# A change to a kernel

A Trainium2 kernel in raw Bass. Each change is traced through the code before it is run; then its result is given, and at the end why.

## The inputs

From the reference program:

~~~python
kernel_name = 'mk_gnn_ffn_d1_gnn_r32_8a2679'
~~~

The reference program's inputs, by name, type and shape:

~~~text
x: float32 [3125, 256]
src: int32 [53125]
dst: int32 [53125]
L0_gnn_W: float32 [256, 256]
L0_ffn_router_w: float32 [8, 256]
L0_ffn_w1: float32 [8, 256, 256]
L0_ffn_b1: float32 [8, 256]
L0_ffn_w2: float32 [8, 256, 256]
L0_ffn_b2: float32 [8, 256]
~~~

## The kernel

This version passes the check below. Parts that the changes do not touch are left out, as marked.

~~~python
import concourse.bass as bass
from concourse import mybir
from contextlib import ExitStack
F32 = mybir.dt.float32
F16 = mybir.dt.float16
I32 = mybir.dt.int32
U32 = mybir.dt.uint32
ALU = mybir.AluOpType
ACT = mybir.ActivationFunctionType
AXX = mybir.AxisListType.X
P = 128
def gnn_moe(nc, x, src, dst, W, router_w, w1, b1, w2, b2, out):
    N, D = x.shape
    E = src.shape[0]
    NE = router_w.shape[0]
    KD = D // P
    NT = -(-N // P)
    NP = NT * P
    FULL = N // P
    TAIL = N - FULL * P
    GROUP = 4
    GPT = P // GROUP
    NG = NT * GPT
    NH = -(-NG // P)
    WIN = P
    COLS = GROUP * NT
    SETW = 4
    SPT = GPT // SETW
    SD = SETW * GROUP
    STEP = 16
    STEPS = GPT // STEP
    SPS = STEP // SETW
    NS = NT * SPT
    BT = 5
    NB = NT // BT
    EC = 104
    DL = 64
    DH = 2 * NT
    DB = 16
    DR = 4
    EQ = 4
    NCH = EC * EQ
    EP = NCH * P
    TAB = EP + 4 * P
    PADNODE = NP
    PADVAL = float(PADNODE * NP + PADNODE)
    MAXR = -(-EP // WIN)
    EPS = 1e-5
    CONSTS = 14
    assert NT % BT == 0 and NB % 2 == 1 and EP >= E and KD == 2 and NT * P == NP
    ctx = ExitStack()
    with ctx:
        def sb(name, shape, dt):
            return ctx.enter_context(nc.sbuf_tensor(name, shape, dt))
        def sem(name):
            return ctx.enter_context(nc.semaphore(name))
        X = sb("X", [P, NT, D], F32)
        identf = sb("identf", [P, P], F32)
        identh = sb("identh", [P, P], F16)
        WT = sb("WT", [P, KD, D], F32)
# ... lines 61 to 87 left out
        ARENA = 57600
        arena = sb("arena", [P, ARENA], F16)
        AT = arena[:, 0:2 * NT * BT * P].rearrange("p (t a c) -> p t a c", t=2 * BT, a=NT)
        o = 2 * NT * BT * P
        H = arena[:, o:o + 2 * NT * D].rearrange("p (s t d) -> p s t d", s=2, t=NT)
        o += 2 * NT * D
        CNT = arena[:, o:o + 2 * NT * P].rearrange("p (s c) -> p s c", s=2)
# ... lines 95 to 98 left out
        XR = 8
        RB = 3
        YR = 6
        HB = 3
        GT = 8
        REG = NP + P
        ROW = 2 * D + 8
        MT = (2 * N - NE) // P + NE
        assert MT % GT == 0 and MT // GT <= 7
        NGR = MT // GT
        MUL = BT * NE
        taken = [0]
        def half(cols):
            taken[0] += cols
            return arena[:, taken[0] - cols:taken[0]]
# ... lines 114 to 121 left out
        MOE = 2 * max(taken[0], 2 * NT * 2 * D)
        wrows = sb("wrows", [P, NH, WIN], F32)
        SECOND = 43600
        second = sb("second", [P, SECOND // 2], F16)
# ... lines 126 to 169 left out
        winI = late(P, [NG], I32)
        lowwI = late(P, [NG], I32)
        keywI = late(P, [NG], I32)
        keyf = late(P, [NG], F32)
        low2 = late(P, [NG, 2], F16)
        key2 = late(P, [NG, 2], F16)
# ... lines 176 to 238 left out
        gbase = sb("gbase", [P, NG], F32)
# ... lines 240 to 248 left out
        bank = [ctx.enter_context(nc.psum_tensor(f"bank{i}", [P, 512], F32)) for i in range(8)]
        xs = nc.dram_tensor("dispatched_rows", [NE * REG + P, ROW // 2], I32, kind="Internal").ap()
        ybuf = nc.dram_tensor("expert_rows", [2 * NP, D], F32, kind="Internal").ap()
        edge_table = nc.dram_tensor("edge_table", [TAB, 1], F32, kind="Internal").ap()
# ... lines 253 to 292 left out
        s_p = sem("pool_chain")
        s_idx = sem("window_starts_ready")
        s_wg = sem("windows_gathered")
        s_wt = sem("windows_in_psum")
        s_key = sem("window_keys_ready")
        s_hot = sem("onehots_ready")
        s_cnt = sem("counts_in_psum")
        s_cc = sem("counts_copied")
        s_at = [sem("even_tiles_transposed"), sem("odd_tiles_transposed")]
        s_turn = sem("tile_transposes_begun")
        s_ag = sem("aggregates_in_psum")
        s_aa = sem("aggregates_added")
        s_window = sem("window_starts_seen")
        s_round_end = sem("round_done")
        s_vr = sem("vector_chain_in_rounds")
        s_stat = sem("tile_statistics_done")
        s_disp = [sem(f"chunks_dispatched_{u}") for u in range(RB)]
# ... lines 310 to 325 left out
        s_ew = sem("expert_weights_loaded")
# ... lines 327 to 330 left out
        s_espread = sem("powers_of_two_in_psum")
        s_es = sem("powers_of_two_copied")
        s_whi = sem("first_weight_parts_ready")
        s_wlo = sem("second_weight_parts_ready")
        s_ct = sem("expert_counts_in_psum")
        s_list = sem("tile_list_ready")
        s_tail = sem("row_ends_known")
        s_zero = sem("row_ends_cleared")
        s_scal = sem("tile_scales_ready")
        s_hid = sem("hidden_in_psum")
        s_gelu = sem("hidden_ready")
        s_hhi = sem("first_hidden_parts_ready")
        s_hlo = sem("second_hidden_parts_ready")
        s_y = sem("expert_outputs_in_psum")
        s_yd = sem("expert_outputs_scaled")
        s_idx2 = sem("return_rows_known")
        s_planes = [sem(f"expert_rows_loaded_{c}") for c in range(NB)]
        s_fin = sem("outputs_ready")
        s_out = sem("outputs_written")
        block = ctx.enter_context(nc.Block())
        DCUT = (4, 7, 12)
        HR = 5
        CB = 4
        AR = 5
        AF = 4
        PER = ((NT + 1) // 2, NT // 2)
        AGR = NB * NT
        AB = NT // BT
        CF = SPT
        assert AB == BT == 5 and SPT == 8 and STEPS == 2
        SHIFT = BT + 1
        AFTER_SET = {1: 0, 3: 1, 5: 2, 7: 3}
        XUP = float(1 << 11)
        LAG = 2
        TABS = 13
        EXPO1 = float(127 + 15 + 126)
        HI = (range(0), range(0, 4), range(4, 8), range(8, 12), range(12, 2 * NE))
        LO = (range(0), range(0), range(0, 3), range(3, 6), range(6, 10))
        ZEROS = NE + 1 + -(-2 * (NP - N) // P)
        EXPO = float(127 + 15 + 126 - (D.bit_length() - 1))
        def expert_values(engine, tensor, g, top):
            return nc.values_load_multi_w_load_instructions(
                tensor[0:1, g * GT:(g + 1) * GT], engines=(engine,), min_val=0, max_val=top,
                skip_runtime_bounds_check_because="the list of tiles is clamped where it is made")[1]
        def half_slot(q):
            return bank[4 + q % 4][:, 0:D]
        def row_slot(q):
            return bank[q][:, 0:D]
        def turn_slot(c, q):
            return bank[q][:, c % 2 * D:(c % 2 + 1) * D]
        def logit_slot(c):
            return bank[7 - 2 * (c % 2)][:, c * MUL:(c + 1) * MUL]
        def feat_slot(q):
            return bank[q][:, D:2 * D]
        def feature_loop(eng, rows, features):
            AHEAD = 2
            for q in range(AHEAD):
                rows(0, q)
            with eng.Fori(0, NT // 5 - 1) as i:
                for q in range(5):
                    n = q + AHEAD
                    rows(i + n // 5 if n >= 5 else i, n % 5)
                    features(i, q)
            for q in range(5):
                if q + AHEAD < 5:
                    rows(NT // 5 - 1, q + AHEAD)
                features(NT // 5 - 1, q)
        def chunk_at(t):
            return ((t - SHIFT) // BT, (t - SHIFT) % BT) if t >= SHIFT else None
        def transposed(t):
            return 16 * (t // 2) + 16
        def load_notes(eng, j, row):
            eng.dma_start(infos[:, j, :], xs[bass.ds(row, P), D:D + 2].bitcast(F32)).then_inc(s_inf[j // GT], 16)
        @block.sync
        def _(sp):
# ... lines 406 to 421 left out
            sp.dma_start(X[0:cut, FULL, :], x[FULL * P:FULL * P + cut, :]).then_inc(s_x, 16)
            sp.dma_start(X[cut:TAIL, FULL, :], x[FULL * P + cut:N, :]).then_inc(s_x, 16)
            sp.wait_ge(s_val, 1)
            sp.wait_ge(s_const, 1)
            tab = edge_table.rearrange("n o -> (n o)")
            sp.dma_start(tab[0:EP].rearrange("(p c) -> p c", c=EQ * P), eval_[:]).then_inc(s_table, 16)
            sp.dma_start(tab[EP:TAB].rearrange("(p c) -> p c", p=1), padrow[:]).then_inc(s_table, 16)
            for o, dram in enumerate((w1, w2)):
                for e in range(NE):
                    sp.dma_start(wpass[:, e, o, :].rearrange("p (k c) -> p k c", k=KD),
                                 dram[e, :, :].rearrange("(k p) c -> p k c", p=P)).then_inc(s_wpass, 16)
            sp.wait_ge(s_rounds, 1)
            R = sp.value_load(roundsI[0:1, 0:1], min_val=1, max_val=MAXR)
            with sp.Fori(0, R) as r:
                for t in range(NT):
                    sp.wait_ge(s_cc, r * NS + (t + 1) * SPT + CB)
                    sp.sem_inc(s_turn, 1)
                    sp.wait_ge(s_ag, r * AGR + (max(t // BT - 1, 0) * NT + 1))
                    sp.sem_inc(s_turn, 1)
                    sp.dma_start_transpose(AT[:, t % (2 * BT), :, :], CNT[:, t % 2, :]).then_inc(s_at[t % 2], 16)
            sp.wait_ge(s_cnt, R * NS + CF)
            def load_expert(e):
                for o, dram in enumerate((w1, w2)):
                    sp.dma_start(wf[:, bass.ds(e, 1), o, :].rearrange("p a (k c) -> p (a k) c", k=KD),
                                 dram[bass.ds(e, 1), :, :].rearrange("a (k p) c -> p (a k) c", p=P)).then_inc(s_ew, 16)
            load_expert(0)
            with sp.Fori(1, NE) as e:
                load_expert(e)
            sp.wait_ge(s_tabs, TABS)
            sp.dma_start(b2rep[:].rearrange("p e d -> p (e d)"),
                         b2.rearrange("e d -> (e d)").unsqueeze(0).to_broadcast([P, NE * D])).then_inc(s_b2, 16)
            sp.dma_start(xs[NE * REG:NE * REG + P, :], zrow[:]).then_inc(s_zero, 16)
            for a in range(2 * N, 2 * NP, P):
                n = min(P, 2 * NP - a)
                sp.dma_start(ybuf[a:a + n, :], zrow[0:n, 0:D].bitcast(F32)).then_inc(s_zero, 16)
            sp.wait_ge(s_tail, 1)
            ends = nc.values_load_multi_w_load_instructions(
                tailI[0:1, :], engines=(mybir.EngineType.SP,), min_val=0, max_val=NE * REG,
                skip_runtime_bounds_check_because="an expert has at most as many rows as there are nodes")[1]
            for end in ends:
                sp.dma_start(xs[bass.ds(end, P), :], zrow[:]).then_inc(s_zero, 16)
            sp.wait_ge(s_zero, 16 * ZEROS)
            for u in range(RB):
                sp.wait_ge(s_disp[u], 16 * 2 * BT * len(range(u, NB, RB)))
            sp.wait_ge(s_list, 1)
            def load_rows(j, row):
                u = j % XR
                if j >= XR:
                    sp.wait_ge(s_hid, j - XR + 1)
                sp.dma_start_transpose(xts[:, u, :, :], xs[bass.ds(row, P), 0:D].bitcast(F16)).then_inc(s_xt[u], 16)
# ... lines 472 to 495 left out
        def _(pool):
# ... lines 497 to 500 left out
            pool.memset(X[:, FULL, :], 0.0).then_inc(s_pad, 1)
            pool.sem_inc(s_hadd, HR)
            n = [0]
            def const(ins):
                n[0] += 1
                ins.then_inc(s_const, 1)
            def iota(tile, pattern, mult):
                const(pool.iota(tile, pattern=pattern, base=0, channel_multiplier=mult,
                                allow_small_or_imprecise_dtypes=True))
            const(pool.memset(padrow[:], PADVAL))
            const(pool.memset(identf[:], 0.0))
            pool.wait_ge(s_const, n[0])
            const(pool.affine_select(out=identf[:], in_=identf[:], compare_op=ALU.not_equal, fill=1.0,
                                     base=0, pattern=[[-1, P]], channel_multiplier=1))
            const(pool.memset(ones[:], 1.0))
            const(pool.memset(bmax[:], 0.0))
            const(pool.memset(zerosh[:], 0.0))
            iota(iotaf[:], [[1, P]], 0)
            iota(thrg[:], [[P, NH]], 1)
            iota(kwin[:], [[WIN, MAXR]], 0)
            iota(keytabf[:], [[1, NT], [NT, GROUP]], 0)
            iota(gbase[:], [[COLS, NG]], 0)
            pool.wait_ge(s_const, n[0])
            const(pool.tensor_copy(identh[:], identf[:]))
            const(pool.tensor_copy(iotah[:], iotaf[:]))
            const(pool.tensor_copy(keytab[:], keytabf[:]))
# ... lines 527 to 537 left out
            def gather_windows():
                for h in range(NH):
                    n = min(P, NG - h * P)
                    pool.indirect_dma_start(wrows[0:n, h, :], None, edge_table,
                                            bass.IndirectOffsetOnAxis(startI[0:n, h:h + 1], 0)).then_inc(s_wg, 16)
            pool.wait_ge(s_idx, 1)
            gather_windows()
            with pool.Fori(0, NT // 5) as i:
# ... lines 546 to 550 left out
            R = pool.value_load(roundsI[0:1, 0:1], min_val=1, max_val=MAXR)
            with pool.Fori(0, R) as r:
                pool.wait_ge(s_idx, r + 2)
                pool.wait_ge(s_wt, r + 1)
                pool.sem_inc(s_window, 1)
                gather_windows()
            pool.wait_ge(s_wg, R * (16 * NH) + 16 * NH)
            pool.wait_ge(s_aa, R * AGR + AF)
            pool.sem_inc(s_window, 1)
            pool.memset(done[:], 0.0).then_inc(s_round_end, 1)
            k = [0]
            def table(ins):
                k[0] += 1
                ins.then_inc(s_tabs, 1)
            def count_up(tile, pattern, mult, base=0):
                table(pool.iota(tile, pattern=pattern, base=base, channel_multiplier=mult,
                                allow_small_or_imprecise_dtypes=True))
# ... lines 568 to 606 left out
        def _(act):
# ... lines 608 to 641 left out
            def copy_rows(i, q):
                act.wait_ge(s_tr, i * 5 + (q + 1 + HR))
                act.activation(xT[:, q, :, :], row_slot(q).rearrange("p (k n) -> p k n", k=KD),
                               ACT.Copy).then_inc(s_xT, 1)
            def copy_features(i, q):
                t = i * 5 + q
                act.wait_ge(s_rs, 1)
                act.wait_ge(s_h, t + 1)
                act.activation(H[:, 0, bass.ds(t, 1), :].rearrange("p o d -> p (o d)"), feat_slot(q),
                               ACT.Copy, scale=rsup[:, bass.ds(t, 1)])
                act.wait_ge(s_rs, 1)
                act.wait_ge(s_hadd, t + 1)
                act.activation(hself[:, q, :], feat_slot(q), ACT.Copy, scale=rs2[:, bass.ds(t, 1)]).then_inc(s_hself, 1)
            feature_loop(act, copy_rows, copy_features)
            def copy_counts(r, t):
                act.wait_ge(s_at[t % 2], r * (16 * PER[t % 2]) + transposed(t))
                for g in range(SPT):
                    act.wait_ge(s_cnt, r * NS + (t * SPT + g + 1 + CF))
                    act.activation(CNT[:, t % 2, :].rearrange("p (a d) -> p a d", a=NT)[:, :, g * SD:(g + 1) * SD],
                                   bank[g % CB][:, 0:NT * SD].rearrange("p (a d) -> p a d", a=NT),
                                   ACT.Copy).then_inc(s_cc, 1)
            act.wait_ge(s_rounds, 1)
            R = act.value_load(roundsI[0:1, 0:1], min_val=1, max_val=MAXR)
# ... lines 665 to 669 left out
            def copy_turned(c):
                for q in range(BT):
                    t = c * BT + q
                    act.wait_ge(s_tr2, t + 1)
                    if c >= 2:
                        act.wait_ge(s_lg, c - 1)
                    act.activation(turned[c % 2][:, q, :, :], turn_slot(c, q).rearrange("p (k n) -> p k n", k=KD),
                                   ACT.Copy).then_inc(s_xT2, 1)
            def first_rows(c):
                if c >= RB:
                    act.wait_ge(s_disp[c % RB], 16 * 2 * BT * (c // RB))
                for q in range(BT):
                    t = c * BT + q
                    act.activation(rows16[:, c % RB, q, 0:D], xn2[:, t % (2 * BT), :], ACT.Copy,
                                   scale=XUP).then_inc(s_xhi, 1)
            def exponentials(c):
                act.wait_ge(s_ex, c + 1)
                act.activation(probs[:], logits[:], ACT.Exp).then_inc(s_exd, 1)
            def first_parts(c):
                for n in HI[c]:
                    x, o = n // 2, n % 2
                    act.wait_ge(s_es, 1)
                    act.wait_ge(s_ew, 16 * 2 * NE)
                    act.activation(wparts[:, x, o, 0, :], wf[:, x, o, :], ACT.Copy,
                                   scale=spread[:, 0, x + o * NE:x + o * NE + 1]).then_inc(s_whi, 1)
# ... lines 695 to 731 left out
        def _(dve):
            dve.sem_inc(s_hc, HR)
            dve.sem_inc(s_aa, AF)
            count = [0]
            def link(ins):
                count[0] += 1
                ins.then_inc(s_v, 1)
                dve.wait_ge(s_v, count[0])
            dve.wait_ge(s_edges, 96)
            dve.tensor_copy(fdst[:], edst[:])
            link(dve.tensor_copy(fsrc[:], esrc[:]))
            dve.scalar_tensor_tensor(eval_[:], fdst[:], float(NP), fsrc[:], ALU.mult, ALU.add).then_inc(s_val, 1)
            dve.wait_ge(s_val, 1)
            dve.tensor_reduce(chmax[:], eval_[:].rearrange("p (q e) -> p q e", q=EQ), AXX, ALU.max).then_inc(s_val, 1)
            L = EQ * P - 1
            link(dve.tensor_tensor(wide[0:EC, 0:L], fdst[:, 0:L], fdst[:, 1:L + 1], ALU.is_gt))
            link(dve.tensor_reduce(unsorted[:], wide[0:EC, 0:L], AXX, ALU.add))
            dve.wait_ge(s_row, 1)
            link(dve.tensor_copy(rowm[:].rearrange("o (p q) -> o q p", q=EQ),
                                 bank[0][0:1, 0:NCH].rearrange("o (q p) -> o q p", q=EQ)))
            dve.tensor_tensor_scan(rowp[:], rowm[:], rowm[:], 0.0, ALU.max, ALU.max).then_inc(s_mrow, 1)
            dve.wait_ge(s_mb, 1)
            dve.wait_ge(s_const, CONSTS)
# ... lines 755 to 760 left out
            dve.wait_ge(s_w, 48)
            dve.tensor_reduce(wmax[:, 0:1], Wsb.rearrange("p h c -> p (h c)"), AXX, ALU.max).then_inc(s_wmax, 1)
            dve.tensor_reduce(wmax[:, 1:2], Wsb.rearrange("p h c -> p (h c)"), AXX, ALU.min).then_inc(s_wmax, 1)
            dve.tensor_reduce(bmax[0:NE, 0:1], b1s, AXX, ALU.max)
            link(dve.tensor_reduce(bmax[0:NE, 1:2], b1s, AXX, ALU.min))
# ... lines 766 to 770 left out
            link(dve.tensor_scalar(highI[:], srcI[:], 6, None, ALU.arith_shift_right))
            twice = lambda a: a.unsqueeze(2).to_broadcast([P, NCH, 2])
            dve.tensor_copy(srclow[:], twice(lowI[:]))
            link(dve.tensor_copy(srchigh[:], twice(highI[:])))
            def source_onehots(first, end):
                for b in range(first, end):
                    if b >= DR:
                        dve.wait_ge(s_hotu, b - DR + 1)
                    for hot, val, c in ((srclows, srclow, DL), (srchighs, srchigh, DH)):
                        shape = [P, DB, c // 2, 2]
                        last = dve.tensor_tensor(hot[:, b % DR, :, :].rearrange("p w (c b) -> p w c b", b=2),
                                                 iotah[:, 0:c].rearrange("p (c b) -> p c b", b=2).unsqueeze(1).to_broadcast(shape),
                                                 val[:, b * DB:(b + 1) * DB, :].unsqueeze(2).to_broadcast(shape), ALU.is_equal)
                    last.then_inc(s_hots, 1)
            source_onehots(0, DCUT[0])
            dve.wait_ge(s_wrow, 1)
            dve.tensor_reduce(wtop[:, 0:1], bank[3][0:1, 0:P], AXX, ALU.max)
            link(dve.tensor_reduce(wtop[:, 1:2], bank[3][0:1, P:2 * P], AXX, ALU.min))
            link(dve.tensor_scalar(wtop[:, 1:2], wtop[:, 1:2], -1.0, None, ALU.mult))
            link(dve.tensor_tensor(wtop[:, 0:1], wtop[:, 0:1], wtop[:, 1:2], ALU.max))
            link(dve.tensor_scalar(wexp[:], wtop[:, 0:1].bitcast(I32), 23, None, ALU.arith_shift_right))
            link(dve.tensor_copy(wtop[:, 1:2], wexp[:]))
            link(dve.tensor_scalar(wtop[:, 2:3], wtop[:, 1:2], -1.0, EXPO, ALU.mult, ALU.add))
            link(dve.tensor_scalar(wtop[:, 2:3], wtop[:, 2:3], 253.0, float(1 << 23), ALU.min, ALU.mult))
            link(dve.tensor_scalar(wtop[:, 3:4], wtop[:, 2:3], -1.0, 254.0 * (1 << 23), ALU.mult, ALU.add))
            dve.tensor_copy(wpow[:], wtop[:, 2:4]).then_inc(s_ws, 1)
            source_onehots(DCUT[0], DCUT[1])
            dve.wait_ge(s_wb, 1)
            link(dve.tensor_copy(scaleb[:], bank[4][:, 0:2]))
            dve.wait_ge(s_grow, 16 * NH)
            for h in range(NH):
                last = dve.tensor_tensor_scan(grow[:, h, :], grow[:, h, :], grow[:, h, :], 0.0, ALU.max, ALU.max)
            link(last)
            link(dve.tensor_tensor(grow[:], grow[:], thr[:].unsqueeze(2).to_broadcast([P, NH, P]), ALU.is_lt))
            link(dve.tensor_reduce(ng[:], grow[:], AXX, ALU.add))
            dve.scalar_tensor_tensor(start[:], cg[:], float(P), ng[:], ALU.mult, ALU.add).then_inc(s_start, 1)
            dve.wait_ge(s_start, 1)
            link(dve.tensor_scalar(startc[:], start[:], float(EP), None, ALU.min))
            dve.tensor_copy(startI[:], startc[:]).then_inc(s_idx, 1)
            source_onehots(DCUT[1], DCUT[2])
            dve.wait_ge(s_strow, 1)
            dve.wait_ge(s_table, 32)
            dve.tensor_copy(bound[:, 0:4 * P], bank[0][0:1, 0:4 * P])
            dve.tensor_copy(bound[:, 4 * P:NH * P], bank[1][0:1, 0:(NH - 4) * P])
            link(dve.tensor_copy(bound[:, NH * P:NH * P + 3 * EC], bank[2][0:1, 0:3 * EC]))
            link(dve.tensor_tensor(diff[:, 0:NG - 1], bound[:, 1:NG], bound[:, 0:NG - 1], ALU.subtract))
            o = NH * P
            dve.tensor_reduce(small[:, 0:1], diff[:, 0:NG - 1], AXX, ALU.max)
            link(dve.tensor_tensor(rowm[:, 0:EC - 1], bound[:, o:o + EC - 1], bound[:, o + EC + 1:o + 2 * EC], ALU.is_gt))
            dve.tensor_reduce(small[:, 1:2], rowm[:, 0:EC - 1], AXX, ALU.add)
            link(dve.tensor_reduce(small[:, 2:3], bound[:, o + 2 * EC:o + 3 * EC], AXX, ALU.add))
            link(dve.tensor_tensor(small[:, 3:4], small[:, 1:2], small[:, 2:3], ALU.add))
            link(dve.tensor_scalar(small[:, 4:5], small[:, 3:4], 0.0, float(EP), ALU.is_gt, ALU.mult))
            link(dve.tensor_tensor(small[:, 5:6], small[:, 4:5], small[:, 0:1], ALU.max))
            link(dve.tensor_scalar(kcmp[:], kwin[:], small[:, 5:6], None, ALU.is_lt))
            link(dve.tensor_reduce(small[:, 6:7], kcmp[:], AXX, ALU.add))
            link(dve.tensor_scalar(small[:, 7:8], small[:, 6:7], 1.0, None, ALU.max))
            dve.tensor_copy(roundsI[:], small[:, 7:8]).then_inc(s_rounds, 1)
            source_onehots(DCUT[2], NCH // DB)
            def layernorm_root(base):
                dve.wait_ge(s_std, base + 1)
                link(dve.reciprocal(rstd[:], lt2[:]))
            def layernorm_second(R):
                dve.wait_ge(s_stat, R * NT)
                me, mo, ve, vo = (stats[:, :, c] for c in (1, 4, 2, 5))
                dve.tensor_tensor(lt1[:], me, mo, ALU.add)
                link(dve.tensor_tensor(lt2[:], me, mo, ALU.subtract))
                dve.tensor_scalar(mean[:], lt1[:], 0.5, None, ALU.mult)
                dve.tensor_tensor(rstd[:], ve, vo, ALU.add)
                link(dve.scalar_tensor_tensor(lt3[:], lt2[:], 0.25, lt2[:], ALU.mult, ALU.mult))
                link(dve.scalar_tensor_tensor(lt2[:], rstd[:], 1.0 / D, lt3[:], ALU.mult, ALU.add))
                dve.tensor_scalar(lt1[:], lt2[:], EPS, None, ALU.add).then_inc(s_var, 1)
                layernorm_root(1)
            def normalise(base, i, q):
                t = i * 5 + q
                dve.wait_ge(s_tr, base * NT + t + 1)
                xt = X[:, bass.ds(t, 1), :].rearrange("p o d -> p (o d)")
                dve.tensor_scalar(xn[:, q, :], xt, mean[:, bass.ds(t, 1)], rstd[:, bass.ds(t, 1)],
                                  ALU.subtract, ALU.mult).then_inc(s_xn, 1)
            def split_features(i, q):
                t = i * 5 + q
                dve.wait_ge(s_hself, t + 1 + HR)
                part = H[:, :, bass.ds(t, 1), :].rearrange("p s o d -> p s (o d)")
                dve.scalar_tensor_tensor(part[:, 1, :], feat_slot(q), rsup[:, bass.ds(t, 1)], part[:, 0, :],
                                         ALU.mult, ALU.subtract).then_inc(s_hc, 1)
            dve.wait_ge(s_var, 1)
            dve.tensor_scalar(mean[:], lt3[:], -1.0, None, ALU.mult)
            layernorm_root(0)
            for q in range(5):
                normalise(0, 0, q)
            dve.wait_ge(s_sqrt, 2)
            link(dve.reciprocal(rs[:], deg[:]))
            dve.tensor_tensor(rs2[:], rs[:], rs[:], ALU.mult)
            dve.tensor_scalar(rsdown[:], rs[:], scaleb[:, 1:2], None, ALU.mult)
            dve.tensor_scalar(rsup[:], rs[:], scaleb[:, 0:1], None, ALU.mult).then_inc(s_rs, 1)
            dve.wait_ge(s_rs, 1)
            with dve.Fori(0, NT // 5 - 1) as i:
                for q in range(5):
                    split_features(i, q)
                    normalise(0, i + 1, q)
            for q in range(5):
                split_features(NT // 5 - 1, q)
            R = dve.value_load(roundsI[0:1, 0:1], min_val=1, max_val=MAXR)
            KR = 6
            with dve.Fori(0, R) as r:
                def rlink(ins, n):
                    ins.then_inc(s_vr, 1)
                    dve.wait_ge(s_vr, r * KR + n)
                pair = lambda a: a.unsqueeze(2).to_broadcast([P, NG, 2])
                rlink(dve.tensor_scalar(startc[:], startc[:], float(WIN), float(EP), ALU.add, ALU.min), 1)
                dve.wait_ge(s_wg, r * (16 * NH) + 16 * NH)
                dve.tensor_copy(startI[:], startc[:]).then_inc(s_idx, 1)
                dve.wait_ge(s_wt, r + 1)
                dve.tensor_copy(winI[:, 0:4 * P], bank[2][:, 0:4 * P])
                rlink(dve.tensor_copy(winI[:, 4 * P:NG], bank[3][:, 0:NG - 4 * P]), 2)
                dve.tensor_scalar(lowwI[:], winI[:], P - 1, None, ALU.bitwise_and)
                rlink(dve.tensor_scalar(keywI[:], winI[:], 7, None, ALU.arith_shift_right), 3)
                rlink(dve.tensor_tensor(keyf[:], keywI[:], gbase[:], ALU.subtract), 4)
                rlink(dve.tensor_scalar(keyf[:], keyf[:], float(2 * COLS), -1.0, ALU.min, ALU.max), 5)
                dve.tensor_copy(low2[:], pair(lowwI[:]))
                rlink(dve.tensor_copy(key2[:], pair(keyf[:])), 6)
                dve.wait_ge(s_sqrt, 2)
                dve.wait_ge(s_hadd, NT + HR)
                def onehots(t, s):
                    n = r * NS + t * SPT + (s + 1) * SPS
                    dve.wait_ge(s_cnt, n)
                    win = bass.ds(t * GPT + s * STEP, STEP)
                    for hot, table, val, c in ((hotlow, iotah[:], low2, P),
                                               (hotkey, keytab[:].rearrange("p a d -> p (a d)"), key2, COLS)):
                        shape = [P, STEP, c // 2, 2]
                        last = dve.tensor_tensor(hot[:, s, :, :].rearrange("p w (c b) -> p w c b", b=2),
                                                 table.rearrange("p (c b) -> p c b", b=2).unsqueeze(1).to_broadcast(shape),
                                                 val[:, win, :].unsqueeze(2).to_broadcast(shape), ALU.is_equal)
                    last.then_inc(s_hot, 1)
                def accumulate(ab, c, q):
                    n = ab * NT + c * BT + q
                    a = c * BT + q
                    dve.wait_ge(s_ag, r * AGR + (n + 2))
                    dve.scalar_tensor_tensor(X[:, a, :], half_slot(n), rsdown[:, a:a + 1], X[:, a, :],
                                             ALU.mult, ALU.add).then_inc(s_aa, 1)
                for s in range(STEPS):
                    onehots(0, s)
                for t in range(NT):
                    chunk = chunk_at(t)
                    if chunk:
                        accumulate(*chunk, 0)
                    if t + 1 < NT:
                        onehots(t + 1, 0)
                    if chunk:
                        accumulate(*chunk, 1)
                        accumulate(*chunk, 2)
                    if t + 1 < NT:
                        onehots(t + 1, 1)
                    if chunk:
                        accumulate(*chunk, 3)
                        accumulate(*chunk, 4)
                for t in range(NT, NT + SHIFT):
                    ab, c = chunk_at(t)
                    for q in range(BT):
                        accumulate(ab, c, q)
                    if ab == NB - 1:
                        dve.wait_ge(s_aa, r * AGR + (ab * NT + (c + 1) * BT + AF))
                        for q in range(BT):
                            dve.bn_stats(stats[:, c * BT + q, :], X[:, c * BT + q, :]).then_inc(s_stat, 1)
            dve.wait_ge(s_round_end, 1)
            layernorm_second(R)
            dve.wait_ge(s_tabs, TABS)
            wide8 = lambda a: a.unsqueeze(2).to_broadcast([P, BT, NE])
            def normalise_chunk(c):
                for q in range(BT):
                    t = c * BT + q
                    if c >= 2:
                        dve.wait_ge(s_tr2, t - 2 * BT + 1)
                        dve.wait_ge(s_xhi, t - 2 * BT + 1)
                    dve.tensor_scalar(xn2[:, t % (2 * BT), :], X[:, t, :], mean[:, t:t + 1], rstd[:, t:t + 1],
                                      ALU.subtract, ALU.mult).then_inc(s_n2, 1)
            def shift_logits(c):
                lg = logit_slot(c).rearrange("p (q e) -> p q e", e=NE)
                dve.wait_ge(s_lg, c + 1)
                link(dve.tensor_reduce(m12[:, 0, :], lg, AXX, ALU.max))
                dve.tensor_tensor(logits[:], lg, wide8(m12[:, 0, :]), ALU.subtract).then_inc(s_ex, 1)
            def second_rows(c):
                for q in range(BT):
                    t = c * BT + q
                    dve.wait_ge(s_xhi, t + 1)
                    dve.scalar_tensor_tensor(rows16[:, c % RB, q, D:2 * D], xn2[:, t % (2 * BT), :], XUP,
                                             rows16[:, c % RB, q, 0:D], ALU.mult, ALU.subtract).then_inc(s_xlo, 1)
            def pick(c):
                note = rows16[:, c % RB, :, 2 * D:ROW].bitcast(F32)
# ... lines 960 to 964 left out
                link(dve.tensor_tensor(probs[:], probs[:], wide8(m12[:, 1, :]), ALU.mult))
                link(dve.tensor_reduce(m12[:, 0, :], probs[:], AXX, ALU.max))
                link(dve.tensor_tensor(eq[:], probs[:], wide8(m12[:, 0, :]), ALU.is_equal))
                link(dve.tensor_tensor(eq[:], eq[:], rev8[:], ALU.mult))
                link(dve.tensor_reduce(m12[:, 2, :], eq[:], AXX, ALU.max))
                link(dve.tensor_tensor(hot1[:], rev8[:], wide8(m12[:, 2, :]), ALU.is_equal))
                dve.tensor_scalar(note[:, :, 1], m12[:, 2, :], -1.0, float(NE), ALU.mult, ALU.add)
                link(dve.scalar_tensor_tensor(picked[:], hot1[:], -4.0, probs[:], ALU.mult, ALU.add))
                link(dve.tensor_reduce(m12[:, 1, :], picked[:], AXX, ALU.max))
                link(dve.tensor_tensor(eq[:], picked[:], wide8(m12[:, 1, :]), ALU.is_equal))
                link(dve.tensor_tensor(eq[:], eq[:], rev8[:], ALU.mult))
                link(dve.tensor_reduce(m12[:, 2, :], eq[:], AXX, ALU.max))
                link(dve.tensor_tensor(hot2[:], rev8[:], wide8(m12[:, 2, :]), ALU.is_equal))
                link(dve.tensor_tensor(picked[:], hot1[:], hot2[:], ALU.add))
# ... lines 979 to 981 left out
                link(dve.tensor_tensor(m12[:, 2, :], m12[:, 0, :], m12[:, 1, :], ALU.add))
                link(dve.tensor_scalar(m12[:, 2, :], m12[:, 2, :], 1e-12, None, ALU.max))
                link(dve.reciprocal(m12[:, 3, :], m12[:, 2, :]))
                dve.tensor_tensor(cw[:, c * BT:(c + 1) * BT, 0], m12[:, 0, :], m12[:, 3, :], ALU.mult)
# ... lines 986 to 990 left out
            def place(c):
                dve.wait_ge(s_rk, c + 1)
                rk = bank[6][:, c * MUL:(c + 1) * MUL].rearrange("p (q e) -> p q e", e=NE)
                link(dve.tensor_tensor(ranks[:], rk, eoff[:], ALU.add))
                if c == NB - 1:
                    link(dve.tensor_scalar(ranks[:, BT - 1, :], ranks[:, BT - 1, :], dead[:], None, ALU.add))
                dve.tensor_tensor(eq[:], ranks[:], hot1[:], ALU.mult)
                link(dve.tensor_tensor(ranks[:], ranks[:], hot2[:], ALU.mult))
                with nc.allow_low_precision(reason="sums of one exact integer and zeros"):
                    dve.tensor_reduce(posI[:, c * BT:(c + 1) * BT, 0], eq[:], AXX, ALU.add)
                    dve.tensor_reduce(posI[:, c * BT:(c + 1) * BT, 1], ranks[:], AXX, ALU.add).then_inc(s_pos, 1)
            def second_parts(pieces):
                for n in pieces:
                    x, o = n // 2, n % 2
                    dve.wait_ge(s_ew, 16 * 2 * NE)
                    dve.wait_ge(s_whi, n + 1)
                    dve.scalar_tensor_tensor(wparts[:, x, o, 1, :], wf[:, x, o, :],
                                             spread[:, 0, x + o * NE:x + o * NE + 1], wparts[:, x, o, 0, :],
                                             ALU.mult, ALU.subtract).then_inc(s_wlo, 1)
            def weight_powers():
                dve.wait_ge(s_erow, 1)
                link(dve.tensor_reduce(etop[:, 0:1], bank[6][0:2 * NE, 0:P], AXX, ALU.max))
                link(dve.scalar_tensor_tensor(etop[:, 1:2], etop[:, 0:1], float(D), bmax[:, 0:1], ALU.mult, ALU.add))
                link(dve.tensor_scalar(eexp[:], etop[:, 0:2].bitcast(I32), 23, None, ALU.arith_shift_right))
# ... lines 1015 to 1023 left out
            def spread_powers():
                dve.wait_ge(s_espread, 1)
                link(dve.tensor_copy(spread[:], bank[6][:, 256:256 + 4 * 2 * NE].rearrange("p (c e) -> p c e", c=4)))
                dve.tensor_tensor(ydown[:], spread[:, 3, 0:NE], spread[:, 2, NE:2 * NE], ALU.mult)
                dve.tensor_scalar(gdown[:], spread[:, 2, 0:NE], 1.0 / XUP, None, ALU.mult).then_inc(s_es, 1)
# ... lines 1029 to 1071 left out
            def select(out, val):
                link(dve.tensor_tensor(tsel2[:], tsel[:], per_tile(val), ALU.mult))
                link(dve.tensor_reduce(out, tsel2[:], AXX, ALU.add))
# ... lines 1075 to 1087 left out
            def read_notes(g):
                at = slice(g * GT, (g + 1) * GT)
                dve.wait_ge(s_inf[g], 16 * GT)
                link(dve.tensor_tensor(samef[:, at], infos[:, at, 1], ej[:, at], ALU.is_equal))
                link(dve.tensor_scalar(otherI[:, at], samef[:, at], -1.0, 1.0, ALU.mult, ALU.add))
                link(dve.tensor_tensor(idxI[:, at], infos[:, at, 0].bitcast(I32), otherI[:, at], ALU.add))
                dve.tensor_tensor(idxI[:, at], idxI[:, at], badI[:, at], ALU.bitwise_or).then_inc(s_idx2, 1)
            def second_hidden(j):
                dve.wait_ge(s_hhi, j + 1)
                dve.scalar_tensor_tensor(hid[:, j % HB, 1, :], hidf[:, j % 2, :], tab[:, 1, j:j + 1],
                                         hid[:, j % HB, 0, :], ALU.mult, ALU.subtract).then_inc(s_hlo, 1)
            def scale_rows(j):
                dve.wait_ge(s_y, j + 1)
                if j >= YR:
                    dve.wait_ge(s_ret[j % YR], 16 * (j // YR))
                if j % GT == 0:
                    chosen[0] = expert_values(mybir.EngineType.DVE, ejI, j // GT, NE - 1)
                dve.scalar_tensor_tensor(ysb[:, j % YR, :], bank[3 + j % 4][:, 0:D], yd[:, j:j + 1],
                                         b2rep[:, bass.ds(chosen[0][j % GT], 1), :].rearrange("p o d -> p (o d)"),
                                         ALU.mult, ALU.add).then_inc(s_yd, 1)
# ... lines 1108 to 1126 left out
        def _(pe):
            mm = pe.matmul
            pe.sem_inc(s_cnt, CF)
            pe.sem_inc(s_ag, 1)
            pe.sem_inc(s_tr, HR)
            pe.wait_ge(s_const, CONSTS)
            pe.wait_ge(s_val, 2)
            for q in range(EQ):
                last = mm(bank[0][0:1, q * EC:(q + 1) * EC], chmax[:, q:q + 1], identf[0:EC, 0:EC], start=True, stop=True)
            last.then_inc(s_row, 1)
            for q in range(EQ):
                last = pe.transpose(bank[2][:, q * EC:(q + 1) * EC], fsrc[:, q * P:(q + 1) * P], identf[0:EC, 0:EC])
            last.then_inc(s_srcT, 1)
            pe.wait_ge(s_mrow, 1)
            mm(bank[1][:, 0:NCH], ones[0:1, :], rowp[:], start=True, stop=True).then_inc(s_mb, 1)
            pe.wait_ge(s_w, 48)
            for k in range(KD):
                for h in range(KD):
                    pe.transpose(bank[5][:, k * D + h * P:k * D + (h + 1) * P], Wsb[:, h, k * P:(k + 1) * P], identf[:])
            for k in range(KD):
                pe.transpose(bank[6][:, k * NE:(k + 1) * NE], rw[:, k * P:(k + 1) * P], identf[0:NE, 0:NE])
                last = pe.transpose(bank[6][:, 64 + k * NE:64 + (k + 1) * NE], b1s[:, k * P:(k + 1) * P], identf[0:NE, 0:NE])
            last.then_inc(s_wT, 1)
            pe.wait_ge(s_wmax, 2)
            for m in range(2):
                last = mm(bank[3][0:1, m * P:(m + 1) * P], wmax[:, m:m + 1], identf[:], start=True, stop=True)
            last.then_inc(s_wrow, 1)
            mm(bank[7][0:DL, 0:DH], zerosh[:, 0:DL], zerosh[:, 0:DH], start=True, stop=False)
            def degrees(first, end):
                for b in range(first, end):
                    pe.wait_ge(s_hots, b + 1)
                    for c in range(DB):
                        last = mm(bank[7][0:DL, 0:DH], srclows[:, b % DR, c, :], srchighs[:, b % DR, c, :],
                                  start=False, stop=False)
                    last.then_inc(s_hotu, 1)
# ... lines 1162 to 1165 left out
            pe.wait_ge(s_start, 1)
            for h in range(NH):
                last = mm(bank[h // 4][0:1, h % 4 * P:(h % 4 + 1) * P], start[:, h:h + 1], identf[:], start=True, stop=True)
            for n, col in enumerate((fdst[:, EQ * P - 1:EQ * P], fdst[:, 0:1], unsorted[:])):
                last = mm(bank[2][0:1, n * EC:(n + 1) * EC], col, identf[0:EC, 0:EC], start=True, stop=True)
            last.then_inc(s_strow, 1)
            degrees(DCUT[1], NCH // DB)
            mm(bank[7][0:DL, 0:DH], zerosh[:, 0:DL], zerosh[:, 0:DH], start=False, stop=True).then_inc(s_deg, 1)
            def transpose_rows(base, i, q):
                pe.wait_ge(s_xn, base * NT + i * 5 + (q + 1))
                for k in range(KD):
                    last = pe.transpose(row_slot(q)[:, k * P:(k + 1) * P], xn[:, q, k * P:(k + 1) * P], identf[:])
                last.then_inc(s_tr, 1)
            def rows(i, q):
                pe.wait_ge(s_hc, i * 5 + (q + 1))
                transpose_rows(0, i, q)
            def features(i, q):
                pe.wait_ge(s_xT, i * 5 + (q + 1))
                for k in range(KD):
                    last = mm(feat_slot(q), xT[:, q, k, :], WT[:, k, :], start=(k == 0), stop=(k == KD - 1))
                last.then_inc(s_h, 1)
            pe.wait_ge(s_wTc, 3)
            pe.wait_ge(s_rounds, 1)
            pe.wait_ge(s_wb, 1)
            feature_loop(pe, rows, features)
            def aggregate(r, ab, c, q):
                n = ab * NT + c * BT + q
                pe.wait_ge(s_aa, r * AGR + (n + 1))
                for j in range(BT):
                    d = ab * BT + j
                    for s in range(2):
                        last = mm(half_slot(n), AT[:, d % (2 * BT), c * BT + q, :], H[:, s, d, :],
                                  start=(j == 0 and s == 0), stop=(j == BT - 1 and s == 1))
                last.then_inc(s_ag, 1)
            def block_ready(r, ab):
                last = ab * BT + BT - 1
                for t in (last - 1, last):
                    pe.wait_ge(s_at[t % 2], r * (16 * PER[t % 2]) + (transposed(t) + 16))
            def step(r, t):
                chunk = chunk_at(t)
                if t < NT:
                    for g in range(SPT):
                        n = t * SPT + g + 1
                        if g % SPS == 0:
                            pe.wait_ge(s_hot, r * (NT * STEPS) + (t * STEPS + g // SPS + 1))
                        pe.wait_ge(s_cc, r * NS + n)
                        for w in range(SETW):
                            last = mm(bank[g % CB][:, 0:NT * SD].rearrange("p (a d) -> p a d", a=NT)[:, :, w * GROUP:(w + 1) * GROUP],
                                      hotlow[:, g // SPS, g % SPS * SETW + w, :], hotkey[:, g // SPS, g % SPS * SETW + w, :],
                                      start=True, stop=True)
                        last.then_inc(s_cnt, 1)
                        if chunk and g in AFTER_SET:
                            q = AFTER_SET[g]
                            if chunk[1] == 0 and q == 0:
                                block_ready(r, chunk[0])
                            aggregate(r, *chunk, q)
                    if chunk:
                        aggregate(r, *chunk, BT - 1)
                else:
                    if chunk[1] == 0:
                        block_ready(r, chunk[0])
                    for q in range(BT):
                        aggregate(r, *chunk, q)
            pe.wait_ge(s_hc, NT + HR)
            R = pe.value_load(roundsI[0:1, 0:1], min_val=1, max_val=MAXR)
            with pe.Fori(0, R) as r:
                pe.wait_ge(s_wg, r * (16 * NH) + 16 * NH)
                pe.wait_ge(s_cc, r * NS + CB)
                for h in range(NH):
                    n = min(P, NG - h * P)
                    last = pe.transpose(bank[2 + h // 4][:, h % 4 * P:h % 4 * P + n], wrows[0:n, h, :], identf[0:n, 0:n])
                last.then_inc(s_wt, 1)
                for t in range(NT + SHIFT):
                    step(r, t)
            pe.wait_ge(s_round_end, 1)
            pe.wait_ge(s_tabs, TABS)
            def turn_rows(c):
                for q in range(BT):
                    t = c * BT + q
                    pe.wait_ge(s_n2, t + 1)
                    if c:
                        pe.wait_ge(s_xT2, t - BT + 1)
                    for k in range(KD):
                        last = pe.transpose(turn_slot(c, q)[:, k * P:(k + 1) * P], xn2[:, t % (2 * BT), k * P:(k + 1) * P], identf[:])
                    last.then_inc(s_tr2, 1)
            def route(c):
                for q in range(BT):
                    t = c * BT + q
                    pe.wait_ge(s_xT2, t + 1)
                    for k in range(KD):
                        last = mm(logit_slot(c)[:, q * NE:(q + 1) * NE], turned[c % 2][:, q, k, :], rwT[:, k, :],
                                  start=(k == 0), stop=(k == KD - 1))
                last.then_inc(s_lg, 1)
            def rank(c):
                pe.wait_ge(s_hs, 2 * c + 1)
                base = bank[6][:, c * MUL:(c + 1) * MUL]
                flat = hots16[:].rearrange("p q e -> p (q e)")
                mm(base, tri[:], flat, start=True, stop=False)
                for d in range(1, BT):
                    mm(base[:, d * NE:MUL], ones16[:], flat[:, 0:MUL - d * NE], start=False, stop=False)
                mm(base.rearrange("p (q e) -> p q e", e=NE), ones16[:],
                   carry16[:, c % 2, :].unsqueeze(1).to_broadcast([P, BT, NE]), start=False, stop=True).then_inc(s_rk, 1)
            pe.wait_ge(s_emax, 2 * NE)
            mm(bank[6][0:2 * NE, 0:P], emax[:, 0, :], identf[:], start=True, stop=True).then_inc(s_erow, 1)
            turn_rows(0)
            route(0)
# ... lines 1272 to 1283 left out
            PARTS = ((0, 0), (0, 1), (1, 0))
# ... lines 1285 to 1302 left out
            def outputs(j):
                pe.wait_ge(s_hlo, j + 1)
                if j >= 4:
                    pe.wait_ge(s_yd, j - 3)
                for k in range(KD):
                    for a, (sh, sw) in enumerate(PARTS):
                        last = mm(bank[3 + j % 4][:, 0:D], hid[:, j % HB, sh, k * P:(k + 1) * P],
                                  wparts[:, bass.ds(expert[j], 1), 1, sw, k * D:(k + 1) * D].rearrange("p e w -> p (e w)"),
                                  start=(k == 0 and a == 0), stop=(k == KD - 1 and a == 2))
                last.then_inc(s_y, 1)
# ... lines 1313 to 1317 left out
_INS = ["x", "src", "dst", "L0_gnn_W", "L0_ffn_router_w", "L0_ffn_w1", "L0_ffn_b1", "L0_ffn_w2", "L0_ffn_b2"]
def kernel(**inputs):
# ... lines 1320 to 1325 left out
    for name in _INS:
        a = _np.ascontiguousarray(inputs[name])
        arrays[f"in_{name}"] = a
        args.append(nc.dram_tensor(f"in_{name}", a.shape, _mybir.dt.from_np(a.dtype), kind="ExternalInput").ap())
    shape = inputs["x"].shape
    args.append(nc.dram_tensor("out", shape, _mybir.dt.float32, kind="ExternalOutput").ap())
# ... lines 1332 to 1335 left out
~~~

## The check

Each version is built for the chip and then run in the instruction-level simulator with its race detector on. The run must end, and the outputs must be finite and agree with the reference within bounds. A version can fail by a data race, a semaphore race, a deadlock, NaN or inf, wrong values, a read of memory that it has not written, or a refusal by the build. The simulator fills memory that was never written with NaN and refuses most reads of bytes that still belong to an earlier tile.

## Change 1, to the kernel above

~~~diff
--- before.py
+++ after.py
@@ -853,6 +853,24 @@
                 part = H[:, :, bass.ds(t, 1), :].rearrange("p s o d -> p s (o d)")
                 dve.scalar_tensor_tensor(part[:, 1, :], feat_slot(q), rsup[:, bass.ds(t, 1)], part[:, 0, :],
                                          ALU.mult, ALU.subtract).then_inc(s_hc, 1)
+            KR = 6
+            def prepare_windows(k, b):
+                def rlink(ins, n):
+                    ins.then_inc(s_vr, 1)
+                    dve.wait_ge(s_vr, k * KR + n)
+                pair = lambda a: a.unsqueeze(2).to_broadcast([P, NG, 2])
+                rlink(dve.tensor_scalar(startc[:], startc[:], float(WIN), float(EP), ALU.add, ALU.min), 1)
+                dve.wait_ge(s_wg, k * (16 * NH) + 16 * NH)
+                dve.tensor_copy(startI[:], startc[:]).then_inc(s_idx, 1)
+                dve.wait_ge(s_wt, k + 1)
+                dve.tensor_copy(winI[:, 0:4 * P], bank[b][:, 0:4 * P])
+                rlink(dve.tensor_copy(winI[:, 4 * P:NG], bank[b + 1][:, 0:NG - 4 * P]), 2)
+                dve.tensor_scalar(lowwI[:], winI[:], P - 1, None, ALU.bitwise_and)
+                rlink(dve.tensor_scalar(keywI[:], winI[:], 7, None, ALU.arith_shift_right), 3)
+                rlink(dve.tensor_tensor(keyf[:], keywI[:], gbase[:], ALU.subtract), 4)
+                rlink(dve.tensor_scalar(keyf[:], keyf[:], float(2 * COLS), -1.0, ALU.min, ALU.max), 5)
+                dve.tensor_copy(low2[:], pair(lowwI[:]))
+                rlink(dve.tensor_copy(key2[:], pair(keyf[:])), 6)
             dve.wait_ge(s_var, 1)
             dve.tensor_scalar(mean[:], lt3[:], -1.0, None, ALU.mult)
             layernorm_root(0)
@@ -864,6 +882,7 @@
             dve.tensor_scalar(rsdown[:], rs[:], scaleb[:, 1:2], None, ALU.mult)
             dve.tensor_scalar(rsup[:], rs[:], scaleb[:, 0:1], None, ALU.mult).then_inc(s_rs, 1)
             dve.wait_ge(s_rs, 1)
+            prepare_windows(0, 5)
             with dve.Fori(0, NT // 5 - 1) as i:
                 for q in range(5):
                     split_features(i, q)
@@ -871,24 +890,8 @@
             for q in range(5):
                 split_features(NT // 5 - 1, q)
             R = dve.value_load(roundsI[0:1, 0:1], min_val=1, max_val=MAXR)
-            KR = 6
             with dve.Fori(0, R) as r:
-                def rlink(ins, n):
-                    ins.then_inc(s_vr, 1)
-                    dve.wait_ge(s_vr, r * KR + n)
-                pair = lambda a: a.unsqueeze(2).to_broadcast([P, NG, 2])
-                rlink(dve.tensor_scalar(startc[:], startc[:], float(WIN), float(EP), ALU.add, ALU.min), 1)
-                dve.wait_ge(s_wg, r * (16 * NH) + 16 * NH)
-                dve.tensor_copy(startI[:], startc[:]).then_inc(s_idx, 1)
                 dve.wait_ge(s_wt, r + 1)
-                dve.tensor_copy(winI[:, 0:4 * P], bank[2][:, 0:4 * P])
-                rlink(dve.tensor_copy(winI[:, 4 * P:NG], bank[3][:, 0:NG - 4 * P]), 2)
-                dve.tensor_scalar(lowwI[:], winI[:], P - 1, None, ALU.bitwise_and)
-                rlink(dve.tensor_scalar(keywI[:], winI[:], 7, None, ALU.arith_shift_right), 3)
-                rlink(dve.tensor_tensor(keyf[:], keywI[:], gbase[:], ALU.subtract), 4)
-                rlink(dve.tensor_scalar(keyf[:], keyf[:], float(2 * COLS), -1.0, ALU.min, ALU.max), 5)
-                dve.tensor_copy(low2[:], pair(lowwI[:]))
-                rlink(dve.tensor_copy(key2[:], pair(keyf[:])), 6)
                 dve.wait_ge(s_sqrt, 2)
                 dve.wait_ge(s_hadd, NT + HR)
                 def onehots(t, s):
@@ -926,6 +929,8 @@
                         accumulate(*chunk, 4)
                 for t in range(NT, NT + SHIFT):
                     ab, c = chunk_at(t)
+                    if t == NT + 1:
+                        prepare_windows(r + 1, 2)
                     for q in range(BT):
                         accumulate(ab, c, q)
                     if ab == NB - 1:
@@ -1184,7 +1189,14 @@
                 for k in range(KD):
                     last = mm(feat_slot(q), xT[:, q, k, :], WT[:, k, :], start=(k == 0), stop=(k == KD - 1))
                 last.then_inc(s_h, 1)
+            def turn_windows(k, b):
+                pe.wait_ge(s_wg, k * (16 * NH) + 16 * NH)
+                for h in range(NH):
+                    n = min(P, NG - h * P)
+                    last = pe.transpose(bank[b + h // 4][:, h % 4 * P:h % 4 * P + n], wrows[0:n, h, :], identf[0:n, 0:n])
+                last.then_inc(s_wt, 1)
             pe.wait_ge(s_wTc, 3)
+            turn_windows(0, 5)
             pe.wait_ge(s_rounds, 1)
             pe.wait_ge(s_wb, 1)
             feature_loop(pe, rows, features)
@@ -1229,13 +1241,10 @@
             pe.wait_ge(s_hc, NT + HR)
             R = pe.value_load(roundsI[0:1, 0:1], min_val=1, max_val=MAXR)
             with pe.Fori(0, R) as r:
-                pe.wait_ge(s_wg, r * (16 * NH) + 16 * NH)
-                pe.wait_ge(s_cc, r * NS + CB)
-                for h in range(NH):
-                    n = min(P, NG - h * P)
-                    last = pe.transpose(bank[2 + h // 4][:, h % 4 * P:h % 4 * P + n], wrows[0:n, h, :], identf[0:n, 0:n])
-                last.then_inc(s_wt, 1)
                 for t in range(NT + SHIFT):
+                    if t == NT + 1:
+                        pe.wait_ge(s_cc, r * NS + (NS + CB))
+                        turn_windows(r + 1, 2)
                     step(r, t)
             pe.wait_ge(s_round_end, 1)
             pe.wait_ge(s_tabs, TABS)
~~~

### Trace

1. The hunks, in order.
   - DVE: the window block of a round becomes `prepare_windows(k, b)`. It touches startc, startI, winI, lowwI, keywI, keyf, low2, key2, s_vr, s_idx, s_wg and s_wt, and reads gbase and banks b and b+1.
   - DVE: `prepare_windows(0, 5)` is added before the feature loop.
   - DVE: the round head keeps only `dve.wait_ge(s_wt, r + 1)`, then the s_sqrt and s_hadd waits.
   - DVE: `prepare_windows(r + 1, 2)` is added at t == NT + 1.
   - PE: `turn_windows(k, b)` is defined, with a call on bank 5 after `pe.wait_ge(s_wTc, 3)`.
   - PE: the block at the round head goes. A wait on s_cc and `turn_windows(r + 1, 2)` come at t == NT + 1.

2. Sizes. NT is a multiple of 5 with NT/5 odd, and the slice `0:NG - 4 * P` must be positive and fit one bank. NG = 32·NT then gives NT = 25, NG = 800, NH = 7, NB = 5, NS = 200, AGR = 125. The h = 0..3 transposes fill 512 columns of bank b. The h = 4, 5, 6 ones fill 128 + 128 + 32 = 288 columns of bank b+1, and DVE copies 0:288. Every column read is written, as fp32 in PSUM.

3. Does PE overwrite live data in banks 5 and 6 at the first call? Bank 5 holds the W transposes (columns 0:512). Bank 6 holds the router and b1 transposes. PE first waits `s_wTc` for 3. The incrementing lines are left out. There are three transposed groups (W, router, b1), and the feature loop relies on that wait for WT, but the exact cover is not printed. Bank 7 holds the degrees and is not touched.

4. Does the feature loop collide with DVE's reads of banks 5 and 6? `row_slot(q)` and `feat_slot(q)` use bank[q], q = 0..4. No overlap. The first later writer is `half_slot(q)` = bank[4 + q % 4] in aggregates. PE waits `s_hc` for NT + HR before the rounds, and DVE raises it after prepare_windows(0). That closes it.

5. Can the front deadlock? DVE in prepare 0 waits s_wg 112 and s_wt 1. The Pool gathers after s_idx 1, which DVE raised with the first startI copy, long before. PE reaches `turn_windows(0, 5)` after its degrees and s_wTc. The printed DVE inputs to those (s_hots, s_ws) all precede the new call. DVE's wait for s_sqrt 2 already stood ahead of the call. PE's s_rounds and s_wb waits move behind the call but are not needed by it. No printed cycle.

6. Gather counts. The Pool does one gather first, then in trip r waits s_idx r + 2 and s_wt r + 1. Prepare(0) raises s_idx to 2 and turn(0) raises s_wt to 1, so gather 1 runs in trip 0. At t == 26 of round 0, prepare(1) waits s_wg 224, which gather 1 gives, and turn(1) gives s_wt 2. In the last round, r = R − 1, prepare(R) and turn(R) wait for 112(R + 1), exactly the R + 1 gathers. The last s_idx is R + 2 and no gather follows it.

7. Are wrows and startI overwritten while in use? Gather r + 1 comes after s_wt r + 1, incremented on PE's last transpose of the old rows; matmuls complete in program order per the Trainium skill (TensorE page). startI is rewritten only after the previous gather's full s_wg. Both close.

8. s_vr. Prepare k waits k·6 + 1..6 and each adds six. Calls are k = 0 before the loop, then r + 1 in trip r, hence 1..R. Before call 1 the value is 6, and its first wait is 7. Consistent. Unlinked results (low2, the first winI half, lowwI) are followed by a linked instruction on the same in-order engine before a consumer, whose completion wait stands between.

9. Does the t == 26 call block? chunk_at(25) = (3, 4) and chunk_at(26) = (4, 0). DVE has accumulated through n = 99, so PE's aggregates through 99 are free to run. PE then waits s_cc r·200 + 204: the initial CB = 4 plus 200 copies. Those copies need s_cnt, s_at and the one-hots, all issued before t = 25. The SP transposes need s_ag only up to 3·25 + 1 = 76 within the round, below the 101 reached with the initial 1. No cycle. Lines 665 to 669 of ACT are left out.

10. Is bank 2 or 3 still read when turn(r + 1) writes? The count sets use bank[g % 4]; s_cc full means every copy is complete. Aggregates at t ≥ 26 use banks 4 to 7. In the next round PE's g = 2, 3 sets write banks 2 and 3, but the first set waits s_hot from `onehots(0, 0)`, which DVE issues after the linked copies of prepare. After the final round `turn_rows` writes these banks behind `s_round_end`, which the Pool raises after s_aa R·125 + 4. DVE's last accumulates follow prepare(R). Closed on both sides.

11. Does prepare(r + 1) spoil low2 or key2? Their readers are `onehots` on DVE, the last at t = 23, with t + 1 = 24. At t = 26 all are issued, DVE runs in order, and linked waits precede the rewrite of low2. Aggregates read AT and H only.

12. Semaphore races. Can s_wt reach r + 2 before a wait for r + 1? Turn(r + 1) needs gather r + 1, issued after the Pool's s_wt r + 1 wait, and the full s_cc, which follows DVE's head wait through s_hot. s_idx r + 3 needs gather r + 1, after the Pool's wait for r + 2. Ordered. A waiter of s_window is not printed; its next increment still follows s_wt, hence the full counts.

13. Storage. winI to key2 are `late(...)` tensors, whose allocator and aliases are left out. They are now written while xn, xT and hself are live; before, they were written after the last split. Earlier edge buffers are finished: s_table 32 was waited, and the degrees are behind s_sqrt. Whether feature-phase buffers share these bytes cannot be decided. gbase is an own tensor under CONSTS. startc already held live values in the early phase.

14. Weighing. Counts, banks and ordering close on printed lines. The riskiest new access is the early write of winI and low2 during the feature phase, whose layout is unseen. Next is the write of banks 5 and 6, closed by `pe.wait_ge(s_wTc, 3)` as far as shown. The bank 2/3 reuse is closed by the s_cc wait of r·NS + NS + CB. The forecast is a pass, with an aliasing data race as the residual risk.

Verdict before the run: it passes the check (chance of passing: 71 in 100).

### Result

The version failed with a data race.

~~~text
RaceCondition: Single-core race (core 0)
WRITE(second) without proper synchronization with prior op WRITE(second) that updates expert_weights_loaded to 96, but this WRITE only waited on expert_weights_loaded >= 0. The prior op is SDMA packets on HWDGE queue of SP (qSPDynamicHW) engines 0,1,2,3,4,5,6,7,8,9,10,11,12,13,14,15 (#63 on engine 0).
Prior Instruction I-321 :  SP DMACopy out=[dt.float32@second_set:R[SP_tmp_319][[10900, 128], [256, 2], [1, 256]], R64[SP_bcreg0_lo:SP_bcreg0_hi]] in=[dt.float32@in_L0_ffn_w2_set:R[SP_tmp_312][[256, 128], [32768, 2], [1, 256]], R64[SP_bcreg0_lo:SP_bcreg0_hi]] queue=qSPDynamicHW mode=Copy oob_is_err=True cce_op=AluOpType.bypass single_packet=False ant_dge_precooked=True  update:S[expert_weights_loaded]+=16
Current Instruction I-4990 : DVE TensorCopy wait:S[windows_in_psum]>=R[DVE_tmp_4987] out=[dt.int32@second_set+2880:[[10900, 128], [1, 512]]] in=[dt.float32@bank2_set:[[512, 128], [1, 512]]] 
~~~

## Trying a fix

The prior write is the sixth expert-weight DMA on SP's queue, a w2 load into `wf`, bringing `s_ew` to 96. The current write is DVE's copy of bank 2 into `winI`, waiting on `s_wt`. Both lie in `second`. SP starts `load_expert` after `s_cnt` reaches R*NS + CF, when the last count set is done. Formerly every `winI` write preceded those counts. Now `prepare_windows(r + 1, 2)` stands at t == NT + 1, so the last trip's call writes `winI` to `key2` after that count, unordered with the loads. Step 13 weighed only the early call. A repair must hold the loads until the last preparation completes. `s_vr` counts six per call, R + 1 calls, so R*6 + 6 covers it. One wait before `load_expert(0)` covers every expert and both weights.

~~~diff
--- before.py
+++ after.py
@@ -441,4 +441,5 @@
                     sp.dma_start_transpose(AT[:, t % (2 * BT), :, :], CNT[:, t % 2, :]).then_inc(s_at[t % 2], 16)
             sp.wait_ge(s_cnt, R * NS + CF)
+            sp.wait_ge(s_vr, R * 6 + 6)
             def load_expert(e):
                 for o, dram in enumerate((w1, w2)):
~~~

The final `s_vr` increment is on the `key2` copy, behind all window writes and reads on DVE, and nothing raises the semaphore afterwards. The last preparation needs only the gather, the PE transposes and the count copies, none of which needs expert weights, so no deadlock arises. The remaining risk is an unseen alias: bytes of `low2` or `key2` reused by feature buffers, or another left-out early writer that this race hid. The early call itself ran before the reported one. Chance of passing: 83 in 100.

The patched version passed the check.

The pass bears out that the fault lay in the missing order between the expert loads and the last preparation, and that no early alias stopped the run; the patched version was not run on a chip. The patch cures the fault by ordering all expert loads behind the last preparation, and keeps both moved calls. It gives up the overlap of those loads with the work between the last count set and that call's end, step NT included. The last preparation needs more than the gather, the transposes and the count copies: on DVE it also stands behind the accumulates of step NT, and so behind their aggregates. None of these needs expert weights, so the absence of a deadlock stands. `sp.wait_ge(s_round_end, 1)` at the same place would also order them, but later.

## Why change 1 failed

Two writes to the same bytes need an order; the rule comes from the message, and the Trainium skill (architecture page) calls unsynced access to one memory a real hazard. Before the change each round's one-hots followed its window writes and fed its counts, so `sp.wait_ge(s_cnt, R * NS + CF)` covered both. On a chip a DVE write landing after the DMA would corrupt weights; not run.

The trace in hindsight. Step 11 closed the rewrite at t = 26 with "all are issued, DVE runs in order". It looked for old readers of `low2` and `key2`, and not for the next owner of the bytes. Step 13 raised aliases of the `late(...)` tensors, but for the early phase alone.

No step visited `sp.wait_ge(s_cnt, R * NS + CF)` ahead of `load_expert(0)`. The expert weights come from DRAM and need no counts, so that wait hints at a reuse of round memory. Step 6 had already established that prepare(R) runs, and step 9 that it does not come before the last count sets. Together they show the release coming before the new writes.

Step 14's "Counts, banks and ordering close on printed lines" was therefore false for ordering, and it ranked the early write of `winI` as the risk instead of the late one. The sharing of `wf` with `winI` was not printed, but the wait pointed to it. The deciding steps 6 and 9 hold.

To carry over. When work is moved from a loop's head to its end to prepare the next trip, check the last trip: find each wait outside the loop that releases the buffers it writes, and test whether that wait still comes after the moved writes.
